# A change to a kernel

A Trainium2 kernel in Tile. Each change is traced through the code before it is run; then its result is given, and at the end why.

## The inputs

From the reference program:

~~~python
kernel_name = 'mk_seq_postln_d1_jaxref_r4_7253f3'
~~~

The reference program's inputs, by name, type and shape:

~~~text
L0_attn_x: float32 [8, 1024, 256]
L0_attn_Wq: float32 [256, 256]
L0_attn_bq: float32 [256]
L0_attn_Wk: float32 [256, 256]
L0_attn_bk: float32 [256]
L0_attn_Wv: float32 [256, 256]
L0_attn_bv: float32 [256]
L0_attn_Wo: float32 [256, 256]
L0_attn_bo: float32 [256]
L0_attn_ln_g: float32 [256]
L0_attn_ln_b: float32 [256]
L0_ffn_ln1_g: float32 [256]
L0_ffn_ln1_b: float32 [256]
L0_ffn_w1: float32 [1024, 256]
L0_ffn_b1: float32 [1024]
L0_ffn_ln2_g: float32 [1024]
L0_ffn_ln2_b: float32 [1024]
L0_ffn_w2: float32 [256, 1024]
L0_ffn_b2: float32 [256]
~~~

## The kernel

This version passes the check below. Parts that the changes do not touch are left out, as marked.

~~~python
from contextlib import ExitStack
import concourse.bass as bass
import concourse.tile as tile
from concourse import mybir
from concourse.masks import make_identity
from concourse._compat import with_exitstack
F32 = mybir.dt.float32
I32 = mybir.dt.int32
F32R = mybir.dt.float32r
AF = mybir.ActivationFunctionType
ALU = mybir.AluOpType
AX = mybir.AxisListType
P = 128
EPS = 1e-5
ROUND = 12582912.0
RSQRT_SEED = float(0x5F3759DF)
@with_exitstack
def attn_ffn_postln_kernel(
    ctx: ExitStack,
    tc: tile.TileContext,
    x: bass.AP,
    wqkv: bass.AP,
    wo: bass.AP,
    w1: bass.AP,
    w2: bass.AP,
    rows: bass.AP,
    cols: bass.AP,
    out: bass.AP,
):
    nc = tc.nc
    B, N, C = x.shape
    HID = w1.shape[1]
    D = 16
    H = C // D
    KC = C // P
    HC = HID // P
    NT = N // P
    G = 4
    NB = NT // G
    TB = G * P
    const = ctx.enter_context(tc.tile_pool(name="const", bufs=1))
    xpool = ctx.enter_context(tc.tile_pool(name="xpool", bufs=1))
    small = ctx.enter_context(tc.tile_pool(name="small", bufs=4))
    big = ctx.enter_context(tc.tile_pool(name="big", bufs=1))
    ps = ctx.enter_context(tc.tile_pool(name="ps", bufs=2, space=bass.MemoryType.PSUM))
# ... lines 46 to 61 stand in the diff
    nc.sync.dma_start(xs[0][:, G:NT, :], x0[:, G:NT, :])
    nc.scalar.dma_start(cols_sb, cols)
    nc.scalar.dma_start(wo_sb, wo.rearrange("(k p) o -> p k o", p=P))
    nc.scalar.dma_start(wqkv_sb[:, :, 2 * C :], w3[:, :, 2 * C :])
    nc.gpsimd.dma_start(
# ... lines 67 to 72 stand in the diff
    ln_g, ln_b = cols_sb[:, 0:2], cols_sb[:, 2:4]
    ln1_g, ln1_b = cols_sb[:, 4:6], cols_sb[:, 6:8]
    ln2_g, ln2_b = cols_sb[:, 8:16], cols_sb[:, 16:24]
    ident = const.tile([P, P], F32, name="ident")
# ... lines 77 to 82 stand in the diff
    nc.gpsimd.affine_select(
        out=mask3, in_=mask3, compare_op=ALU.is_ge, fill=0.0, base=0,
        pattern=[[-D, P // D], [0, D]], channel_multiplier=1,
    )
    nc.gpsimd.affine_select(
        out=mask3, in_=mask3, compare_op=ALU.is_ge, fill=0.0, base=D - 1,
        pattern=[[D, P // D], [0, D]], channel_multiplier=-1,
    )
    def finish_all(steps):
        while True:
            try:
                next(steps)
            except StopIteration as end:
                return end.value
    def rsqrt(v, name):
        n = v.shape[1]
        y = small.tile([P, 2 * NT], F32, tag="ny", name=f"ny_{name}")[:, :n]
        t = small.tile([P, 2 * NT], F32, tag="nt", name=f"nt_{name}")[:, :n]
        yi = y.bitcast(I32)
        nc.vector.tensor_scalar(yi, v.bitcast(I32), 1, None, ALU.logical_shift_right)
        yield
        nc.vector.tensor_scalar(yi, yi, -1.0, RSQRT_SEED, ALU.mult, ALU.add)
        for step in range(3):
            yield
            nc.vector.tensor_tensor(t, y, y, ALU.mult)
            yield
            nc.vector.scalar_tensor_tensor(t, t, -0.5, v, ALU.mult, ALU.mult)
            yield
            nc.vector.scalar_tensor_tensor(y, t, 1.5, y, ALU.add, ALU.mult)
# ... lines 112 to 132 stand in the diff
                yield last
# ... lines 134 to 143 stand in the diff
        nc.vector.tensor_reduce(one, part[:, : n // o], AX.X, ALU.add)
        yield
        total = ps.tile([P, TB], F32, tag="tp", bufs=2, name=f"total_{name}")
        nc.tensor.matmul(total[:, 0:1], ones, one, start=True, stop=True)
        mean = small.tile([P, 1], F32, tag="mean", name=f"mean_{name}")
        nc.vector.tensor_scalar(mean, total[:, 0:1], 1.0 / (P * n), 1e-5, ALU.mult, ALU.max)
# ... lines 150 to 225 stand in the diff
            nc.vector.tensor_scalar(
                wo_c[:, k, :], wo_sb[:, k, :], ln_g[:, k : k + 1], None, ALU.mult
            )
            nc.tensor.matmul(
                pm[:, 0:C], ones, wo_c[:, k, :], start=(k == 0), stop=(k == KC - 1)
            )
        for k in range(KC):
            nc.vector.scalar_tensor_tensor(
                wo_c[:, k, :], pm[:, 0:C], -1.0 / C, wo_c[:, k, :], ALU.mult, ALU.add
            )
    order = ctx.enter_context(tc.manual_schedule())
    blocks = [(b, g) for b in range(B) for g in range(NB)]
    xT, q, qT, ekT, ek, pa = {}, {}, {}, {}, {}, {}
    mb, z, mx, a0, aT, sT, sm = {}, {}, {}, {}, {}, {}, {}
    ys, mvo = {}, {}
    def x_of(i):
        b, g = blocks[i]
        return xs[b][:, g * G : (g + 1) * G, :]
    def turned(dst, src, k, name):
        pt = ps.tile([P, TB], F32, tag="tp", bufs=2, name=name)
        for t in range(G):
            nc.tensor.transpose(pt[:, t * P : (t + 1) * P], src[:, t, k * P : (k + 1) * P], ident)
        nc.scalar.copy(dst, pt)
    def turn_x(i, k):
        if i >= len(blocks):
            return
        if k == 0:
            xT[i] = big.tile([P, KC, TB], F32, tag="xT", bufs=2, name=f"xT_{i}")
        turned(xT[i][:, k, :], x_of(i), k, f"ptx_{i}_{k}")
    def keys(i, c):
        b, g = blocks[i]
        if g == 0 and c == 0:
            mb[b] = small.tile([P, NB, KC], F32, tag="mb", name=f"mb_{b}")
            z[b] = small.tile([P, NB, KC], F32, tag="z", name=f"z_{b}")
        if c == 0:
            mx[i] = small.tile([P, KC], F32, tag="mx", name=f"mx_{i}")
            ekT[i] = []
        pk = ps.tile([P, TB], F32, tag="w", bufs=4, name=f"pk_{i}_{c}")
        for k in range(KC):
            nc.tensor.matmul(
                pk, wqkv_sb[:, k, C + c * P : C + (c + 1) * P], xT[i][:, k, :],
                start=(k == 0), stop=(k == KC - 1),
            )
        nc.vector.tensor_reduce(mx[i][:, c : c + 1], pk, AX.X, ALU.max)
        ekT[i].append(pk)
    def keys_exp(i):
        b, g = blocks[i]
        nb = small.tile([P, KC], F32, tag="nb", name=f"nb_{i}")
        nc.vector.tensor_tensor(mb[b][:, g, :], mx[i], bkv[:, 0:KC], ALU.add)
        more(1)
        nc.vector.tensor_tensor(nb, bkv[:, 0:KC], mb[b][:, g, :], ALU.subtract)
        dst = big.tile([P, KC, TB], F32, tag="ekT", name=f"ekT_{i}")
        for c in range(KC):
            nc.scalar.activation(
                dst[:, c, :], ekT[i][c], AF.Exp, bias=nb[:, c : c + 1],
                accum_out=z[b][:, g, c : c + 1],
            )
        ekT[i] = dst
    def turn_keys(i, t):
        if t == 0:
            ek[i] = big.tile([P, G, C], F32, tag="ek", name=f"ek_{i}")
        pt = ps.tile([P, TB], F32, tag="tp", bufs=2, name=f"pte_{i}_{t}")
        for n in range(2):
            for c in range(KC):
                nc.tensor.transpose(
                    pt[:, (n * KC + c) * P : (n * KC + c + 1) * P],
                    ekT[i][:, c, (t + n) * P : (t + n + 1) * P], ident,
                )
        nc.scalar.copy(ek[i][:, t : t + 2, :].rearrange("p t c -> p (t c)"), pt)
    def queries(i, t):
        if t == 0:
            q[i] = big.tile([P, G, C], F32, tag="q", bufs=2, name=f"q_{i}")
        pq = ps.tile([P, 2, C], F32, tag="w", bufs=4, name=f"pq_{i}_{t}")
        for n in range(2):
            for k in range(KC):
                nc.tensor.matmul(
                    pq[:, n, :], xT[i][:, k, (t + n) * P : (t + n + 1) * P],
                    wqkv_sb[:, k, 0:C], start=(k == 0), stop=(k == KC - 1),
                )
        nc.vector.tensor_tensor(
            q[i][:, t : t + 2, :], pq, bq_b.unsqueeze(1).to_broadcast([P, 2, C]), ALU.add
# ... lines 307 to 309 left out
    def queries_max(i):
        qm = small.tile([P, G * H], F32, tag="qm", bufs=2, name=f"qm_{i}")
        nc.vector.tensor_reduce(qm, heads(i), AX.X, ALU.max)
        nc.gpsimd.tensor_tensor(
            heads(i), heads(i), qm.unsqueeze(2).to_broadcast([P, G * H, D]), ALU.subtract
# ... lines 315 to 317 left out
    def queries_sum(i):
        rq = small.tile([P, G * H], F32, tag="rq", bufs=2, name=f"rq_{i}")
        nc.vector.tensor_reduce(rq, heads(i), AX.X, ALU.add)
        more(1)
        nc.vector.reciprocal(rq, rq)
        nc.gpsimd.tensor_tensor(
            heads(i), heads(i), rq.unsqueeze(2).to_broadcast([P, G * H, D]), ALU.mult
        )
    def turn_queries(i, k):
        if not 0 <= i < len(blocks):
            return
        if k == 0:
            qT[i] = big.tile([P, KC, TB], F32, tag="qT", bufs=3, name=f"qT_{i}")
        turned(qT[i][:, k, :], q[i], k, f"ptq_{i}_{k}")
    def keys_x(i, c):
        if c == 0:
            pa[i] = ps.tile([P, KC, C], F32, tag="w", bufs=4, name=f"pa_{i}")
        for t in range(G):
            nc.tensor.matmul(
                pa[i][:, c, :], ek[i][:, t, c * P : (c + 1) * P], x_of(i)[:, t, :],
                start=(t == 0), stop=(t == G - 1),
            )
    def blocks_sum(b):
        m = small.tile([P, KC], F32, tag="m", name=f"m_{b}")
        nc.vector.tensor_tensor(m, mb[b][:, 0, :], mb[b][:, 1, :], ALU.max)
        e = small.tile([P, NB, KC], F32, tag="e", name=f"e_{b}")
        more(1)
        nc.vector.tensor_tensor(
            e, mb[b], m.unsqueeze(1).to_broadcast([P, NB, KC]), ALU.subtract
        )
        nc.scalar.activation(e, e, AF.Exp)
        return e, m
    def blocks_weights(b, e, m):
        nc.vector.tensor_tensor(z[b], z[b], e, ALU.mult)
        more(1)
        nc.vector.tensor_tensor(m, z[b][:, 0, :], z[b][:, 1, :], ALU.add)
        more(1)
        nc.vector.reciprocal(m, m)
        more(1)
        nc.vector.tensor_tensor(e, e, m.unsqueeze(1).to_broadcast([P, NB, KC]), ALU.mult)
    def first_block(b, e):
        for c in range(KC):
            nc.scalar.activation(
                a0[b][:, c, :], a0[b][:, c, :], AF.Copy, scale=e[:, 0, c : c + 1]
            )
    def second_block(b, e):
        for c in range(KC):
            nc.vector.scalar_tensor_tensor(
                a0[b][:, c, :], pa[2 * b + 1][:, c, :], e[:, 1, c : c + 1], a0[b][:, c, :],
                ALU.mult, ALU.add,
            )
    def state_turn(b):
        pt = ps.tile([P, TB], F32, tag="tp", bufs=2, name=f"pta_{b}")
        for k in range(KC):
            for c in range(KC):
                nc.tensor.transpose(
                    pt[:, (k * KC + c) * P : (k * KC + c + 1) * P],
                    a0[b][:, c, k * P : (k + 1) * P], ident,
                )
        aT[b] = big.tile([P, KC, C], F32, tag="aT", name=f"aT_{b}")
        nc.scalar.copy(aT[b].rearrange("p k c -> p (k c)"), pt)
    def state_values(b):
        pst = ps.tile([P, TB], F32, tag="tp", bufs=2, name=f"pst_{b}")
        sT[b] = big.tile([P, KC, P], F32, tag="sT", name=f"sT_{b}")
        for c in range(KC):
            for k in range(KC):
                nc.tensor.matmul(
                    pst[:, c * P : (c + 1) * P],
                    wqkv_sb[:, k, 2 * C + c * P : 2 * C + (c + 1) * P],
                    aT[b][:, k, c * P : (c + 1) * P], start=(k == 0), stop=(k == KC - 1),
                )
        for c in range(KC):
            nc.vector.scalar_tensor_tensor(
                sT[b][:, c, :], pst[:, c * P : (c + 1) * P], bkv[:, KC + c : KC + c + 1],
                mask, ALU.add, ALU.mult,
            )
    def state_out(b, c):
        if c == 0:
            sm[b] = big.tile([P, KC, P + C], F32, tag="sm", name=f"sm_{b}")
        pm = ps.tile([P, TB], F32, tag="tp", bufs=2, name=f"psm_{b}_{c}")
        s0, m0 = (0, P) if c == 0 else (C, 0)
        nc.tensor.transpose(pm[:, s0 : s0 + P], sT[b][:, c, :], ident)
        nc.tensor.matmul(
            pm[:, m0 : m0 + C], sT[b][:, c, :], wo_c[:, c, :], start=True, stop=True
        )
        nc.scalar.copy(sm[b][:, c, :], pm[:, 0 : P + C])
    def attend(i, t):
        if not 0 <= i < len(blocks):
            return
        b, g = blocks[i]
# ... lines 408 to 414 stand in the diff
                po[:, c * P : c * P + P + C], qT[i][:, c, t * P : (t + 1) * P],
                sm[b][:, c, :], start=(c == 0), stop=(c == KC - 1), skip_group_check=True,
            )
        o = big.tile([P, KC, P], F32, tag="o", bufs=4, name=f"o_{i}_{t}")
        nc.scalar.copy(o, po.rearrange("p (i c) -> p i c", c=P)[:, 0:4:3, :])
        nc.scalar.copy(ys[i][:, t, :], po[:, P : P + C])
        st = small.tile([P, 6], F32, tag="sto", name=f"sto_{i}_{t}")
        def rest():
            nc.vector.bn_stats(st, o.rearrange("p i c -> p (i c)"))
            yield
            nc.vector.bn_aggr(mvo[b][:, g * G + t, :], st)
        soon.append(rest())
    def norm(b, tiles):
        xb, n = xs[b], len(tiles)
        lo, hi = tiles[0], tiles[-1] + 1
        v = small.tile([P, 2 * NT], F32, tag="nv", name=f"nvo_{b}_{lo}")[:, :n]
        nc.vector.tensor_scalar(v, mvo[b][:, lo:hi, 1], EPS, None, ALU.add)
        yield
        rs = yield from rsqrt(v, f"o_{b}_{lo}")
        yield
        mv = small.tile([P, NT, 2], F32, tag="mvy", name=f"mvy_{b}_{lo}")[:, :n, :]
        late = []
        for t in tiles:
            nc.vector.scalar_tensor_tensor(
                xb[:, t, :], ys[2 * b + t // G][:, t % G, :], rs[:, t - lo : t - lo + 1],
                xb[:, t, :], ALU.mult, ALU.add,
            )
            yield
            st = small.tile([P, 6], F32, tag="st", name=f"st_y_{b}_{t}")
            nc.vector.bn_stats(st, xb[:, t, :])
            yield
            nc.vector.bn_aggr(mv[:, t - lo, :], st)
            yield
        v = small.tile([P, 2 * NT], F32, tag="nv", name=f"nvy_{b}_{lo}")[:, : 2 * n]
        nc.vector.tensor_scalar(v[:, :n], mv[:, :, 1], EPS, None, ALU.add)
        yield
        nc.vector.tensor_scalar(v[:, n:], mv[:, :, 1], 1.0 + EPS, EPS * EPS, ALU.mult, ALU.add)
        yield
        rs = yield from rsqrt(v, f"y_{b}_{lo}")
        yield
        sh = small.tile([P, NT], F32, tag="shy", name=f"shy_{b}_{lo}")[:, :n]
        nc.vector.scalar_tensor_tensor(sh, mv[:, :, 0], -1.0, rs[:, :n], ALU.mult, ALU.mult)
        rs2 = rs2_all[:, b * NT + lo : b * NT + hi]
        yield
        nc.vector.tensor_tensor(rs2, rs[:, n:], rs[:, :n], ALU.mult)
        yield
        nc.vector.tensor_tensor(rs2, rs2, v[:, :n], ALU.mult)
        for t in tiles:
# ... lines 463 to 474 stand in the diff
        rs2 = rs2_all[:, b * NT + g * G : b * NT + (g + 1) * G]
        nc.gpsimd.tensor_tensor(
            h0[i], x_of(i), rs2.unsqueeze(2).to_broadcast([P, G, C]), ALU.mult
        )
        nc.gpsimd.dma_start(
            x_of(i), bout.unsqueeze(1).to_broadcast([P, G, C]), accum_op=ALU.add
# ... lines 481 to 557 stand in the diff
                x_t, x_t, rs[:, t : t + 1], sh[:, t : t + 1], ALU.mult, ALU.add
            )
# ... lines 560 to 636 stand in the diff
                while queue and next(queue[0], soon) is soon:
                    queue.pop(0)
                if queue:
                    break
    def apply(n):
        for _ in range(n):
            if applies:
                x_t, sh, rs = applies.pop(0)
                nc.scalar.activation(x_t, x_t, AF.Identity, bias=sh, scale=rs)
    def slot():
        if ffn:
            next(slots, None)
    turn_x(0, 0)
    turn_x(0, 1)
    for i in range(len(blocks) + NB):
        real, ffn = i < len(blocks), i >= len(blocks)
        b, g = i // NB, i % NB
        first = g == 0 and b > 0
        if first:
            second_block(b - 1, e)
        if real:
            keys(i, 0)
        turn_x(i + 1, 0)
        apply(1)
        if first:
            state_turn(b - 1)
        slot()
        if real:
            keys(i, 1)
            keys_exp(i)
        if first:
            state_values(b - 1)
        slot()
        more(4)
        if real:
            queries(i, 0)
        next(prep, None)
        more(4)
        turn_x(i + 1, 1)
        if g == 1 and real:
            e, m = blocks_sum(b)
        if first:
            state_out(b - 1, 0)
            slot()
            state_out(b - 1, 1)
        else:
            attend(i - NB, 0)
        more(4)
        slot()
        if real:
            queries(i, 2)
            more(1)
            queries_max(i)
        if first:
            attend(i - NB, 0)
        more(4)
        if real:
            turn_keys(i, 0)
        if g == 1 and real:
            blocks_weights(b, e, m)
        attend(i - NB, 1)
        next(prep, None)
        more(6)
        slot()
        if real:
            turn_keys(i, 2)
        turn_queries(i - 1, 0)
        attend(i - NB, 2)
        apply(1)
        more(6)
        slot()
        if real:
            queries_exp(i)
            keys_x(i, 0)
        next(prep, None)
        more(6)
        turn_queries(i - 1, 1)
        apply(1)
        if real:
            queries_sum(i)
# ... lines 717 to 719 left out
        if real:
            keys_x(i, 1)
            if g == 0:
                a0[b] = big.tile([P, KC, C], F32, tag="a0", bufs=2, name=f"a0_{b}")
                nc.scalar.copy(a0[b], pa[i])
            nc.gpsimd.dma_start(
                x_of(i), crow.unsqueeze(1).to_broadcast([P, G, C]), accum_op=ALU.add
# ... lines 727 to 730 left out
        if i > 0:
            next(prep, None)
        if b == B:
            later.append(norm(B - 1, range(g * G, (g + 1) * G)))
        elif g == 1 and b > 0:
            later.append(norm(b - 1, range(NT)))
        if i == len(blocks) - 2:
            for _ in prep:
                pass
            next(slots)
    for _ in slots:
        more(8)
        apply(2)
    while soon or later or applies:
        more(1)
        apply(1)
_OUT_SHAPE = (8, 1024, 256)
def kernel(**inputs):
# ... lines 749 to 751 left out
    from concourse import mybir as _mybir
    from concourse.bass_utils import run_bass_kernel_spmd as _run
    a = {name: _np.asarray(v) for name, v in inputs.items()}
    at = {name[len("L0_attn_"):]: v for name, v in a.items() if name.startswith("L0_attn_")}
    ff = {name[len("L0_ffn_"):]: v for name, v in a.items() if name.startswith("L0_ffn_")}
    laid = {
# ... lines 758 to 762 left out
        "rows": _np.concatenate([at["bq"], at["bk"], at["bv"], at["bo"], ff["b2"], ff["b1"]]),
        "cols": _np.concatenate(
            [at["ln_g"], at["ln_b"], ff["ln1_g"], ff["ln1_b"], ff["ln2_g"], ff["ln2_b"]]
# ... lines 766 to 769 left out
    for name, v in laid.items():
        v = _np.ascontiguousarray(v)
        arrays[f"in_{name}_dram"] = v
        args.append(nc.dram_tensor(f"in_{name}_dram", v.shape, _mybir.dt.from_np(v.dtype), kind="ExternalInput").ap())
    args.append(nc.dram_tensor("out_0_dram", _OUT_SHAPE, _mybir.dt.float32, kind="ExternalOutput").ap())
# ... lines 775 to 778 left out
~~~

## The check

Each version is built for the chip and then run in the instruction-level simulator with its race detector on. The run must end, and the outputs must be finite and agree with the reference within bounds. A version can fail by a data race, a semaphore race, a deadlock, NaN or inf, wrong values, a read of memory that it has not written, or a refusal by the build. The simulator fills memory that was never written with NaN and refuses most reads of bytes that still belong to an earlier tile. Tile gives a tile its slot at its first write; tiles of one tag take their slots in the order in which the code first writes them, while other ready work may be reordered; a deadlock over slots is found when the kernel is built.

## Change 1, to the kernel above

~~~diff
--- before.py
+++ after.py
@@ -46,16 +46,17 @@
     wqkv_sb = const.tile([P, KC, 3 * C], F32, name="wqkv_sb")
     wo_sb = const.tile([P, KC, C], F32, name="wo_sb")
     t1 = const.tile([P, KC, HID], F32R, name="t1")
-    t2 = const.tile([P, HC, C], F32R, name="t2")
+    t2 = const.tile([P, HC, C + 2], F32R, name="t2")
     rows_sb = const.tile([P, 3, C], F32, name="rows_sb")
     cols_sb = const.tile([P, cols.shape[1]], F32, name="cols_sb")
     xs = [xpool.tile([P, NT, C], F32, tag=f"x{b}", name=f"x{b}") for b in range(B)]
     x0 = x[0].rearrange("(p t) c -> p t c", p=P)
     w3 = wqkv.rearrange("(k p) o -> p k o", p=P)
     bkv = const.tile([P, 2 * KC], F32, name="bkv")
+    b1 = const.tile([P, HC], F32, name="b1")
     nc.sync.dma_start(xs[0][:, 0:G, :], x0[:, 0:G, :])
     nc.scalar.dma_start(wqkv_sb[:, :, C : 2 * C], w3[:, :, C : 2 * C])
-    with nc.allow_non_contiguous_dma("two vectors of 256"):
+    with nc.allow_non_contiguous_dma("vectors of 512 and 1024"):
         nc.gpsimd.dma_start(bkv, rows[C : 3 * C].rearrange("(i p) -> p i", p=P))
     nc.scalar.dma_start(wqkv_sb[:, :, 0:C], w3[:, :, 0:C])
     nc.gpsimd.dma_start(rows_sb[:, 0, :], rows[0:C].partition_broadcast(P))
@@ -67,6 +68,8 @@
         rows_sb[:, 1:3, :].rearrange("p a c -> p (a c)"),
         rows[3 * C : 5 * C].partition_broadcast(P),
     )
+    with nc.allow_non_contiguous_dma("vectors of 512 and 1024"):
+        nc.gpsimd.dma_start(b1, rows[5 * C :].rearrange("(i p) -> p i", p=P))
     for b in range(1, B):
         nc.sync.dma_start(xs[b], x[b].rearrange("(p t) c -> p t c", p=P))
     bq_b, bo_b, b2_b = rows_sb[:, 0, :], rows_sb[:, 1, :], rows_sb[:, 2, :]
@@ -77,6 +80,9 @@
     make_identity(nc, ident)
     ones = const.tile([P, P], F32, name="ones")
     nc.vector.memset(ones, 1.0)
+    pick = const.tile([2, 2, P], F32, name="pick")
+    for i in range(2):
+        nc.vector.tensor_scalar(pick[:, i, :], ones[:2, :], ident[:2, i : i + 1], None, ALU.mult)
     mask = const.tile([P, P], F32, name="mask")
     nc.gpsimd.memset(mask, 1.0)
     mask3 = mask.rearrange("p (h d) -> p h d", d=D)
@@ -112,21 +118,20 @@
         return y
     gs1 = const.tile([P, KC], F32, name="gs1")
     inv2 = const.tile([P, 1], F32, name="inv2")
-    brow = const.tile([P, HID], F32R, name="brow")
-    ones_r = const.tile([P, P], F32R, name="ones_r")
+    bh = const.tile([P, HC], F32, name="bh")
+    shift = const.tile([P, 1], F32, name="shift")
+    gm = const.tile([P, HC], F32, name="gm")
     g2sum = const.tile([P, C], F32, name="g2sum")
     bout = const.tile([P, C], F32, name="bout")
-    nc.vector.memset(ones_r.bitcast(F32), 1.0)
     def quantise(w, t_sb, inv, name):
-        t_all = t_sb.rearrange("p a b -> p (a b)")
-        n = t_all.shape[1]
+        n = w.shape[0] // P * w.shape[1]
         o = min(w.shape[1], 512)
         def pieces(what):
             for k in range(w.shape[0] // P):
                 for c in range(0, w.shape[1], o):
                     piece = big.tile([P, TB], F32, tag="hA", bufs=4, name=f"{what}_{name}_{k}_{c}")
                     nc.sync.dma_start(piece[:, :o], w[k * P : (k + 1) * P, c : c + o])
-                    yield k * w.shape[1] + c, piece[:, :o]
+                    yield k, c, piece[:, :o]
         def ahead(it):
             last = next(it)
             for piece in it:
@@ -134,10 +139,10 @@
                 last = piece
             yield last
         part = small.tile([P, 8], F32, tag="part", name=f"part_{name}")
-        for i, piece in ahead(pieces("wm")):
+        for i, (k, c, piece) in enumerate(ahead(pieces("wm"))):
             yield
             nc.vector.tensor_reduce(
-                part[:, i // o : i // o + 1], piece, AX.X, ALU.add, apply_absolute_value=True
+                part[:, i : i + 1], piece, AX.X, ALU.add, apply_absolute_value=True
             )
         yield
         one = small.tile([P, 1], F32, tag="one", name=f"one_{name}")
@@ -150,76 +155,77 @@
         scale = small.tile([P, 1], F32, tag="scale", name=f"scale_{name}")
         nc.vector.reciprocal(scale, mean)
         nc.vector.reciprocal(inv, scale)
-        for i, piece in ahead(pieces("wq")):
+        for k, c, piece in ahead(pieces("wq")):
             yield
             nc.vector.tensor_scalar(piece, piece, scale, 1.0, ALU.mult, ALU.min)
             nc.vector.tensor_scalar(piece, piece, -1.0, ROUND, ALU.max, ALU.add)
-            nc.vector.tensor_scalar(t_all[:, i : i + o], piece, ROUND, None, ALU.subtract)
-    def spread(made, cols, vec, name):
-        if not made:
-            made.append(big.tile([P, HC, P], F32, tag="h0", bufs=2, name=f"col_{name}"))
-        for j in cols:
-            nc.vector.tensor_scalar(made[0][:, j, :], ones, vec[:, j : j + 1], None, ALU.mult)
-        return made[0]
+            nc.vector.tensor_scalar(t_sb[:, k, c : c + o], piece, ROUND, None, ALU.subtract)
+    def rows_of(w, vecs, n, name):
+        m = vecs(0).shape[1]
+        pr = ps.tile([P, TB], F32, tag="tp", bufs=2, name=f"pr_{name}")
+        for j in range(n):
+            nc.tensor.matmul(pr[:m, :C], vecs(j), w(j), start=(j == 0), stop=(j == n - 1))
+        row = big.tile([P, TB], F32, tag="hA", bufs=4, name=f"row_{name}")[:m, :C]
+        nc.vector.tensor_copy(row, pr[:m, :C])
+        yield
+        pb = ps.tile([P, 2, C], F32, tag="tp", bufs=2, name=f"pb_{name}")
+        for i in range(m):
+            nc.tensor.matmul(
+                pb[:, i, :], pick[:m, i, :], row, start=(i == 0), stop=(i == m - 1),
+                skip_group_check=True,
+            )
+        return pb
     def prepare1():
         inv1 = const.tile([P, 1], F32, name="inv1")
         yield from quantise(w1, t1, inv1, "w1")
         nc.vector.tensor_scalar(gs1, ln1_g, inv1, None, ALU.mult)
-        sel = const.tile([P, 1], F32, name="sel")
-        nc.vector.tensor_tensor(sel, ident[:, 0:1], ident[:, 1:2], ALU.subtract)
-        for j in range(0, HID, 512):
-            yield
-            b1_b = big.tile([P, TB], F32, tag="hA", bufs=4, name=f"b1_{j}")
-            nc.sync.dma_start(
-                b1_b, rows[5 * C + j : 5 * C + j + TB].partition_broadcast(P)
-            )
-            col = spread([], range(KC), ln1_b, f"1_{j}")
-            yield
-            pb = ps.tile([P, TB], F32, tag="tp", bufs=2, name=f"pb_{j}")
+        yield
+        pb = ps.tile([P, TB], F32, tag="tp", bufs=2, name="pb1")
+        for j in range(HC):
             for k in range(KC):
                 nc.tensor.matmul(
-                    pb, col[:, k, :], t1[:, k, j : j + 512].bitcast(F32),
-                    start=(k == 0), stop=(k == KC - 1),
+                    pb[:, j : j + 1], t1[:, k, j * P : (j + 1) * P].bitcast(F32),
+                    ln1_b[:, k : k + 1], start=(j == 0 and k == 0),
+                    stop=(j == HC - 1 and k == KC - 1), skip_group_check=True,
                 )
-            full = b1_b
-            nc.vector.scalar_tensor_tensor(full, pb, inv1, b1_b, ALU.mult, ALU.add)
-            yield
-            hi = big.tile([P, TB], F32R, tag="hA", bufs=4, name=f"hi_{j}")
-            nc.vector.tensor_copy(hi, full)
-            nc.vector.tensor_scalar(full, full, ident[:, 1:2], None, ALU.mult)
-            nc.vector.scalar_tensor_tensor(
-                brow[:, j : j + 512], hi.bitcast(F32), sel, full, ALU.mult, ALU.add
-            )
+        nc.vector.scalar_tensor_tensor(bh, pb[:, 0:HC], inv1, b1, ALU.mult, ALU.add)
     def prepare2():
         yield from quantise(w2, t2, inv2, "w2")
-        for i, vec in enumerate((ln2_g, ln2_b)):
-            made = []
-            for j in range(0, HC, 2):
+        yield
+        gb = cols_sb[:, 8:24].rearrange("p (v j) -> p v j", v=2)
+        pg = yield from rows_of(
+            lambda j: t2[:, j, :C].bitcast(F32), lambda j: gb[:, :, j], HC, "2"
+        )
+        nc.vector.tensor_copy(g2sum, pg[:, 0, :])
+        nc.vector.scalar_tensor_tensor(bout, pg[:, 1, :], inv2, b2_b, ALU.mult, ALU.add)
+        yield
+        power = const.tile([P, HC], F32, name="power")
+        nc.vector.tensor_scalar(
+            power.bitcast(I32), ln2_g.bitcast(I32), -0x800000, None, ALU.bitwise_and
+        )
+        nc.vector.tensor_scalar(
+            gm.bitcast(I32), ln2_g.bitcast(I32), 0x7FFFFF, 0x3F800000,
+            ALU.bitwise_and, ALU.bitwise_or,
+        )
+        inv = const.tile([P, HC], F32, name="inv_gm")
+        nc.vector.reciprocal(inv, gm)
+        nc.vector.tensor_copy(t2[:, :, C], inv)
+        nc.vector.tensor_tensor(t2[:, :, C + 1], inv, t2[:, :, C].bitcast(F32), ALU.subtract)
+        for j in range(HC):
+            if j % 2 == 0:
                 yield
-                col = spread(made, (j, j + 1), vec, f"2_{i}")
-            yield
-            pg = ps.tile([P, TB], F32, tag="tp", bufs=2, name=f"ps2_{i}")
-            for j in range(HC):
-                nc.tensor.matmul(
-                    pg[:, 0:C], col[:, j, :], t2[:, j, :].bitcast(F32),
-                    start=(j == 0), stop=(j == HC - 1),
-                )
-            if i == 0:
-                nc.vector.tensor_copy(g2sum, pg[:, 0:C])
-            else:
-                nc.vector.scalar_tensor_tensor(bout, pg[:, 0:C], inv2, b2_b, ALU.mult, ALU.add)
+            nc.vector.tensor_scalar(
+                t2[:, j, :C], t2[:, j, :C].bitcast(F32), power[:, j : j + 1], None, ALU.mult
+            )
     rs2_all = const.tile([P, B * NT], F32, name="rs2_all")
     wo_c = const.tile([P, KC, C], F32, name="wo_c")
     crow = const.tile([P, C], F32, name="crow")
     def prepare0():
         yield
-        col = spread([], range(KC), ln_b, "0")
-        pc = ps.tile([P, TB], F32, tag="tp", bufs=2, name="ps_crow")
-        for k in range(KC):
-            nc.tensor.matmul(
-                pc[:, 0:C], col[:, k, :], wo_sb[:, k, :], start=(k == 0), stop=(k == KC - 1)
-            )
-        nc.vector.tensor_tensor(crow, pc[:, 0:C], bo_b, ALU.add)
+        pc = yield from rows_of(
+            lambda k: wo_sb[:, k, :], lambda k: ln_b[:, k : k + 1], KC, "0"
+        )
+        nc.vector.tensor_tensor(crow, pc[:, 0, :], bo_b, ALU.add)
         yield
         pm = ps.tile([P, TB], F32, tag="tp", bufs=2, name="ps_mean")
         for k in range(KC):
@@ -408,7 +414,7 @@
         if g == 0 and t == 0:
             mvo[b] = small.tile([P, NT, 2], F32, tag="mvo", name=f"mvo_{b}")
         if t == 0:
-            ys[i] = big.tile([P, G, C], F32, tag="y", bufs=5, name=f"y_{i}")
+            ys[i] = big.tile([P, G, C], F32, tag="y", bufs=4, name=f"y_{i}")
         po = ps.tile([P, TB], F32, tag="o", bufs=2, name=f"po_{i}_{t}")
         for c in range(KC):
             nc.tensor.matmul(
@@ -463,12 +469,8 @@
             applies.append(
                 (xb[:, t, :], sh[:, t - lo : t - lo + 1], rs[:, t - lo : t - lo + 1])
             )
-    SLOTS = len(blocks) * HC
-    LEAD = HC + 3
-    h0, hT, h, u, pf, mv, rs, sc, ms = {}, {}, {}, {}, {}, {}, {}, {}, {}
-    def halves(hi, lo, src, gain):
-        nc.scalar.activation(hi, src, AF.Copy, scale=gain)
-        nc.vector.scalar_tensor_tensor(lo, src, gain, hi.bitcast(F32), ALU.mult, ALU.subtract)
+    RING = (("xT", 2), ("xT", 2), ("ekT", 1), ("ek", 1), ("q", 2), ("q", 2), ("qT", 3), ("qT", 3), ("qT", 3))
+    h0, hT, ph, u, sq, sums, sn, pf, mv, rs, sc, ms = {}, {}, {}, {}, {}, {}, {}, {}, {}, {}, {}, {}
     def enter(i):
         b, g = blocks[i]
         h0[i] = big.tile([P, G, C], F32, tag="h0", bufs=2, name=f"h0_{i}")
@@ -481,77 +483,117 @@
         )
     def turn_input(i, k):
         if k == 0:
-            tag, bufs = ("xT", 2) if i % 2 == 0 else ("qT", 3)
             hT[i] = [
-                big.tile([P, KC, TB], F32R, tag=tag, bufs=bufs, name=f"hT_{i}_{s}")
-                for s in range(2)
+                big.tile([P, KC, TB], F32R, tag="hA", bufs=4, name=f"hT_{i}_{n}") for n in range(2)
             ]
-        pt = ps.tile([P, TB], F32, tag="tp", bufs=2, name=f"pth_{i}_{k}")
+        pt = ps.tile([P, TB], F32, tag="tp", name=f"pth_{i}_{k}")
         for t in range(G):
             nc.tensor.transpose(
                 pt[:, t * P : (t + 1) * P], h0[i][:, t, k * P : (k + 1) * P], ident
             )
-        halves(hT[i][0][:, k, :], hT[i][1][:, k, :], pt, gs1[:, k : k + 1])
-    def hidden(m):
-        i, t, half = m // HC, m % HC // 2, m % 2
-        if half == 0:
-            if t == 0:
-                h[i] = []
-                mv[i] = small.tile([P, 2 * G, 2], F32, tag="mvh", name=f"mvh_{i}")
-                if i == 0:
-                    nc.vector.memset(mv[i][:, :G, :], 1.0)
-            tag, bufs = ("hA", 4) if i % 2 == 0 else ("y", 5)
-            h[i].append(big.tile([P, HID], F32, tag=tag, bufs=bufs, name=f"h_{i}_{t}"))
-            h[i, t] = small.tile([P, 2], F32, tag="total", name=f"total_{i}_{t}")
-        cols_j = slice(half * 512, (half + 1) * 512)
-        ph = ps.tile([P, TB], F32, tag="w", bufs=4, name=f"ph_{m}")
+        gain, (hi, lo) = gs1[:, k : k + 1], hT[i]
+        nc.scalar.activation(hi[:, k, :], pt, AF.Copy, scale=gain)
+        nc.vector.scalar_tensor_tensor(
+            lo[:, k, :], pt, gain, hi[:, k, :].bitcast(F32), ALU.mult, ALU.subtract
+        )
+    def hidden(n):
+        i, j = n // HC, n % HC
+        tag, bufs = ("w", 4) if i == 0 else (("o", 2), ("o", 2), ("tp", 2))[n % 3]
+        ph[n] = ps.tile([P, TB], F32, tag=tag, bufs=bufs, name=f"ph_{n}")
         for s in range(2):
             for k in range(KC):
                 nc.tensor.matmul(
-                    ph, hT[i][s][:, k, t * P : (t + 1) * P], t1[:, k, cols_j],
-                    start=(s == 0 and k == 0), stop=False,
+                    ph[n], t1[:, k, j * P : (j + 1) * P], hT[i][s][:, k, :],
+                    start=(s == 0 and k == 0), stop=(s == 1 and k == KC - 1),
                 )
-        nc.tensor.matmul(ph, ones_r, brow[:, cols_j], start=False, stop=True)
-        nc.scalar.activation(
-            h[i][t][:, cols_j], ph, AF.Gelu, accum_out=h[i, t][:, half : half + 1]
-        )
-        if half == 1:
-            nc.vector.tensor_scalar(
-                mv[i][:, G + t, 0:1], h[i, t][:, 0:1], h[i, t][:, 1:2], -1.0 / HID,
-                ALU.add, ALU.mult,
-            )
-    def squares(i, t):
-        sq = big.tile([P, HID], F32, tag="sq", name=f"sq_{i}_{t}")
-        nc.scalar.activation(
-            sq, h[i][t], AF.Square, bias=mv[i][:, G + t, 0:1], accum_out=mv[i][:, G + t, 1:2]
-        )
-    def turn(s):
-        i, j = s // HC, s % HC
-        tag, bufs = (("q", 2), ("ekT", 1), ("q", 2), ("ek", 1))[s % 4]
-        u[s] = big.tile([P, 2, TB], F32R, tag=tag, bufs=bufs, name=f"u_{s}")
-        pt = ps.tile([P, TB], F32, tag="tp", bufs=2, name=f"pt2_{s}")
+        nc.scalar.activation(ph[n], ph[n], AF.Gelu, bias=bh[:, j : j + 1])
+        tag, bufs = RING[n % len(RING)]
+        u[n] = big.tile([P, 2, TB], F32R, tag=tag, bufs=bufs, name=f"u_{n}")
+        nc.scalar.activation(u[n][:, 0, :], ph[n], AF.Copy, scale=gm[:, j : j + 1])
+    def lower(n):
+        j = n % HC
+        nc.vector.scalar_tensor_tensor(
+            u[n][:, 1, :], ph[n], gm[:, j : j + 1], u[n][:, 0, :].bitcast(F32),
+            ALU.mult, ALU.subtract,
+        )
+    def squares(n):
+        i, j = n // HC, n % HC
+        sq[n] = big.tile([P, TB], F32, tag="sq", bufs=3, name=f"sq_{n}")
+        nc.scalar.activation(sq[n], ph[n], AF.Square, bias=shift)
+        if j == 1:
+            sums[i] = big.tile([P, TB], F32, tag="sums", bufs=2, name=f"sums_{i}")
+        if j > 0:
+            first = sq[n - 1] if j == 1 else sums[i]
+            nc.gpsimd.tensor_tensor(sums[i], first, sq[n], ALU.add)
+    def sum_squares(i):
+        pq = ps.tile([P, TB], F32, tag="tp", name=f"psq_{i}")
         for t in range(G):
-            nc.tensor.transpose(
-                pt[:, t * P : (t + 1) * P], h[i][t][:, j * P : (j + 1) * P], ident
-            )
-        halves(u[s][:, 0, :], u[s][:, 1, :], pt, ln2_g[:, j : j + 1])
-    def product(s):
-        i, j = s // HC, s % HC
+            nc.tensor.matmul(
+                pq[:, t : t + 1], sums[i][:, t * P : (t + 1) * P], ones[:, 0:1],
+                start=(t == 0), stop=(t == G - 1), skip_group_check=True,
+            )
+        sn[i] = small.tile([P, G], F32, tag="sn", name=f"sn_{i}")
+        nc.vector.tensor_scalar(sn[i], pq[:, 0:G], 1.0 / HID, EPS, ALU.mult, ALU.add)
+    def product(n):
+        i, j = n // HC, n % HC
         if j == 0:
             pf[i] = [
-                ps.tile([P, 2, C], F32, tag="o", bufs=2, name=f"pf_{i}_{n}") for n in range(2)
+                ps.tile([P, C + 2], F32, tag="w", bufs=4, name=f"pf_{i}_{t}") for t in range(G)
             ]
         for t in range(G):
-            for n in range(2):
+            for s in range(2):
                 nc.tensor.matmul(
-                    pf[i][t // 2][:, t % 2, :], u[s][:, n, t * P : (t + 1) * P], t2[:, j, :],
-                    start=(j == 0 and t % 2 == 0 and n == 0),
-                    stop=(j == HC - 1 and n == 1), skip_group_check=True,
+                    pf[i][t], u[n][:, s, t * P : (t + 1) * P], t2[:, j, :],
+                    start=(j == 0 and s == 0), stop=(j == HC - 1 and s == 1),
                 )
-    def finish(i, mean, rs):
+    def scales(i):
+        if i == 0:
+            mv[-1] = small.tile([P, G, 2], F32, tag="mvf", name="mvf_none")
+            nc.vector.memset(mv[-1], 1.0)
+        v = small.tile([P, 2 * G], F32, tag="nv", name=f"nv_f_{i}")
+        nc.vector.tensor_scalar(v[:, :G], mv[i - 1][:, :, 1], EPS, None, ALU.add)
+        yield
+        total = small.tile([P, G], F32, tag="total", name=f"total_{i}")
+        for t in range(G):
+            nc.vector.tensor_copy(total[:, t : t + 1], pf[i][t][:, C : C + 1])
+            yield
+        for t in range(G):
+            nc.vector.tensor_tensor(
+                total[:, t : t + 1], total[:, t : t + 1], pf[i][t][:, C + 1 : C + 2], ALU.add
+            )
+            yield
+        dev = small.tile([P, G], F32, tag="dev", name=f"dev_{i}")
+        nc.vector.tensor_scalar(dev, total, 1.0 / HID, shift, ALU.mult, ALU.add)
+        yield
+        nc.vector.scalar_tensor_tensor(dev, dev, -1.0, dev, ALU.mult, ALU.mult)
+        yield
+        nc.vector.tensor_tensor(v[:, G:], sn[i], dev, ALU.add)
+        yield
+        rs[i] = yield from rsqrt(v, f"f_{i}")
+        yield
+        sc[i] = small.tile([P, G], F32, tag="sc", name=f"sc_{i}")
+        nc.vector.tensor_scalar(sc[i], rs[i][:, G:], inv2, None, ALU.mult)
+        yield
+        ms[i] = small.tile([P, G], F32, tag="ms", name=f"ms_{i}")
+        nc.vector.scalar_tensor_tensor(ms[i], total, -1.0 / HID, sc[i], ALU.mult, ALU.mult)
+    def output(i, t):
+        x_t = x_of(i)[:, t, :]
+        nc.vector.scalar_tensor_tensor(
+            x_t, pf[i][t][:, :C], sc[i][:, t : t + 1], x_t, ALU.mult, ALU.add
+        )
+    def add_mean(i, t):
+        x_t = x_of(i)[:, t, :]
+        nc.vector.scalar_tensor_tensor(x_t, g2sum, ms[i][:, t : t + 1], x_t, ALU.mult, ALU.add)
+    def result_stats(i, t):
+        if t == 0:
+            mv[i] = small.tile([P, G, 2], F32, tag="mvf", name=f"mvf_{i}")
+        st = small.tile([P, 6], F32, tag="st", name=f"st_f_{i}_{t}")
+        nc.vector.bn_stats(st, x_of(i)[:, t, :])
+        nc.vector.bn_aggr(mv[i][:, t, :], st)
+    def finish(i, rs):
         b, g = blocks[i]
         sh = small.tile([P, G], F32, tag="sh", name=f"sh_{i}")
-        nc.vector.scalar_tensor_tensor(sh, mean, -1.0, rs, ALU.mult, ALU.mult)
+        nc.vector.scalar_tensor_tensor(sh, mv[i][:, :, 0], -1.0, rs, ALU.mult, ALU.mult)
         for t in range(G):
             x_t = x_of(i)[:, t, :]
             nc.gpsimd.tensor_scalar(
@@ -560,77 +602,76 @@
         nc.sync.dma_start(
             out[b].rearrange("(p t) c -> p t c", p=P)[:, g * G : (g + 1) * G, :], x_of(i)
         )
-    def add_mean(i, t):
-        x_t = x_of(i)[:, t, :]
-        nc.vector.scalar_tensor_tensor(x_t, g2sum, ms[i][:, t : t + 1], x_t, ALU.mult, ALU.add)
-    def result_stats(i, t):
-        if i == len(blocks) - 1 and t == 0:
-            mv[i + 1] = small.tile([P, 2 * G, 2], F32, tag="mvh", name=f"mvh_{i + 1}")
-        st = small.tile([P, 6], F32, tag="st", name=f"st_f3_{i}_{t}")
-        nc.vector.bn_stats(st, x_of(i)[:, t, :])
-        nc.vector.bn_aggr(mv[i + 1][:, t, :], st)
-    def norms(s):
-        i, j = s // HC, s % HC
-        if j in (0, 1) and i > 0:
-            result_stats(i - 1, 2 * j)
-            result_stats(i - 1, 2 * j + 1)
-        if i == len(blocks):
-            return
-        if j == 2:
-            v = small.tile([P, 2 * G], F32, tag="nv", name=f"nv_f_{i}")
-            nc.vector.tensor_scalar(v[:, :G], mv[i][:, :G, 1], EPS, None, ALU.add)
-            nc.vector.tensor_scalar(v[:, G:], mv[i][:, G:, 1], 1.0 / HID, EPS, ALU.mult, ALU.add)
-            rs[i] = finish_all(rsqrt(v, f"f_{i}"))
-        if j == 3:
-            if i > 0:
-                finish(i - 1, mv[i][:, :G, 0], rs[i][:, :G])
-            sc[i] = small.tile([P, G], F32, tag="sc", name=f"sc_{i}")
-            nc.vector.tensor_scalar(sc[i], rs[i][:, G:], inv2, None, ALU.mult)
-            ms[i] = small.tile([P, G], F32, tag="ms", name=f"ms_{i}")
-            nc.vector.tensor_tensor(ms[i], sc[i], mv[i][:, G:, 0], ALU.mult)
-        if j in (4, 5):
-            add_mean(i, 2 * j - 8)
-            add_mean(i, 2 * j - 7)
-    def outputs(i):
-        for t in range(G):
-            x_t = x_of(i)[:, t, :]
-            nc.vector.scalar_tensor_tensor(
-                x_t, pf[i][t // 2][:, t % 2, :], sc[i][:, t : t + 1], x_t, ALU.mult, ALU.add
-            )
-    def ffn_slots():
+    def ffn_units():
+        CHUNKS = len(blocks) * HC
+        held = small.tile([P, HC], F32, tag="held", bufs=1, name="held")
+        one = small.tile([P, 1], F32, tag="one", name="one_shift")
+        made = iter(range(CHUNKS))
+        todo = []
+        def H():
+            n = next(made, None)
+            if n is not None:
+                hidden(n)
+            if todo:
+                squares(todo.pop(0))
+            if n is not None:
+                todo.append(n)
+            return n
         enter(0)
         yield
+        nc.scalar.activation(held, bh, AF.Gelu, accum_out=one)
         turn_input(0, 0)
         turn_input(0, 1)
-        for s in range(-LEAD, SLOTS):
-            yield
-            m = s + LEAD
-            if m < SLOTS:
-                if m % HC == 0 and m // HC + 1 < len(blocks):
-                    enter(m // HC + 1)
-                hidden(m)
-                if m % HC in (5, 6) and m // HC + 1 < len(blocks):
-                    turn_input(m // HC + 1, m % HC - 5)
-            if 0 <= s + 2 < SLOTS:
-                turn(s + 2)
-            if m % 2 == 0 and 2 <= m < SLOTS + 2:
-                squares((m - 2) // HC, (m - 2) % HC // 2)
-            if s >= 0:
-                norms(s)
-                product(s)
-                if s % HC == HC - 1:
-                    outputs(s // HC)
-        norms(SLOTS)
-        norms(SLOTS + 1)
+        enter(1)
+        yield
+        pk = ps.tile([P, TB], F32, tag="tp", name="pshift")
+        nc.tensor.matmul(pk[:, 0:1], ones, one, start=True, stop=True)
+        nc.vector.tensor_scalar(shift, pk[:, 0:1], -1.0 / HID, None, ALU.mult)
+        low = None
+        for n in range(7):
+            new = H()
+            yield
+            if low is not None:
+                lower(low)
+            low = new
+            if n in (3, 5):
+                turn_input(1, (n - 3) // 2)
+        for i in range(len(blocks)):
+            p = iter(range(i * HC, (i + 1) * HC))
+            for what in "PPHePHPaPHbPHsPcHPdHHH":
+                if what == "P":
+                    product(next(p))
+                elif what == "H":
+                    new = H()
+                    if low is not None:
+                        lower(low)
+                    low = new
+                elif what == "e" and i + 2 < len(blocks):
+                    enter(i + 2)
+                elif what in "ab" and i + 2 < len(blocks):
+                    turn_input(i + 2, "ab".index(what))
+                elif what == "s":
+                    sum_squares(i)
+                elif what == "d":
+                    finish_all(scales(i))
+                    if i > 0:
+                        finish(i - 1, rs[i][:, :G])
+                    for t in range(G):
+                        output(i, t)
+                    for t in range(G):
+                        add_mean(i, t)
+                    for t in range(G):
+                        result_stats(i, t)
+                yield
         last = len(blocks) - 1
         v = small.tile([P, 2 * NT], F32, tag="nv", name="nv_last")[:, :G]
-        nc.vector.tensor_scalar(v, mv[last + 1][:, :G, 1], EPS, None, ALU.add)
-        finish(last, mv[last + 1][:, :G, 0], finish_all(rsqrt(v, "last")))
+        nc.vector.tensor_scalar(v, mv[last][:, :, 1], EPS, None, ALU.add)
+        finish(last, finish_all(rsqrt(v, "last")))
     def preparations():
         yield from prepare0()
         yield from prepare1()
         yield from prepare2()
-    prep, soon, later, applies, slots = preparations(), [], [], [], ffn_slots()
+    prep, soon, later, applies, slots = preparations(), [], [], [], ffn_units()
     def more(n):
         for _ in range(n):
             for queue in (soon, later):
~~~

### Trace

1. Hunks in order.
 - `t2` widens to C+2 columns. `b1` is added with its gpsimd DMA from `rows[5 * C :]`.
 - `pick` [2,2,P] is built from `ones[:2]` and `ident[:2]`.
 - `brow` and `ones_r` go; `bh`, `shift` and `gm` come.
 - `quantise` yields (k, c, piece) and writes `t_sb[:, k, c : c + o]`.
 - `spread` becomes `rows_of` (PSUM `tp`, SBUF `hA`). `prepare0/1/2` are rewritten.
 - `ys` goes from 5 to 4 buffers of tag `y`.
 - The FFN is rewritten: `hT` in `hA`; `ph` in `w` for block 0, then in `o`,`o`,`tp`; `u` in a ring of nine slots; `sq` 3, `sums` 2; `pf` as four `w` tiles.
 - `ffn_units` replaces `ffn_slots`.

2. Sizes. `_OUT_SHAPE` is (8, 1024, 256): B=8, C=256, KC=2, NT=8, NB=2, so 16 blocks. `ln2_g` is `cols_sb[:, 8:16]`, eight columns, so HC=8 and HID=1024. PSUM tags: tp 2 + w 4 + o 2 = 8 banks. `pf` is 258 fp32 = 1032 bytes, within one bank. Each `ph` is 512 fp32, one bank.

3. Does SBUF grow? `sq` plus `sums` take 6144+4096 against 4096 before, +6144. `y` loses 4096, `brow` 4096 and `ones_r` 512; `pick` adds 1024 and `t2` 64. The `hA` slot was already 4096 bytes through `h` and stays so. The net is below the passing version, so space closes.

4. Preparation. `w.shape[0] // P * w.shape[1]` is 2*1024=2048 for w1 and 8*256=2048 for w2, the earlier n. For w1, o=512 gives 4 pieces; for w2, o=256 gives 8. `part` has 8 columns and `part[:, : n // o]` reads 4 or 8, all written. `pick[:, i, :]` row p is ident[p,i], so the matmul with `row` selects row i onto all partitions. `pb` holds 2*256 fp32, one bank; its second group has start=False in columns whose bits the first start cleared, so it overwrites, as the Trainium skill's PSUM page states. `pb1` similarly has start only at j=0,k=0, each further column overwriting once and then adding. These close.

5. Are the extra `t2` columns written before use? `rows_of` reads `t2[:, j, :C]`; columns C and C+1 are written in `prepare2` from `inv`, and the split puts the residual in C+1. At i == 14, `for _ in prep: pass` drains the preparation before `next(slots)`, so every write precedes `product`. `gm` keeps sign out and mantissa with exponent 0, `power` keeps sign and exponent; the product gives the gain. Closed.

6. Does `ys` with four buffers hold? `ys[i]` is first written in trip i+2. `norm(b)` is queued at the end of trip 2b+3, and `ys[2b+4]` is written from trip 2b+6, two trips later, each issuing over 25 steps through `more`. The reads of `ys` are within roughly the first 36 steps of `norm`. That fits.

7. Ring of `u`, period nine. Seven H come first, then the string "PPHePHPaPHbPHsPcPHdHHH", which holds eight P and eight H. In block 0: P0 P1, H7, P2, H8, P3 P4, H9 (slot of u[0], already consumed), P5, H10 (u[1]), P6 P7, H11, then H12 to H14 (u[3] to u[5]). Each predecessor's product precedes it in the code. In block 15 the first H makes 127 and the second only lowers 127, before P127. The ring closes.

8. `sq` and `sums`. `squares` runs one H behind. At 's' of block 0, H10 has issued, so squares reach 9 and sums[0] is complete at 7; sums[1] began with square 9 and takes the second buffer. Closed.

9. Tag `w` in the FFN. `hidden` has `tag, bufs = ("w", 4) if i == 0 else ...` with `i, j = n // HC, n % HC`. The first loop is `for n in range(7)`, giving ph[0] to ph[6] in `w`. Their last readers (gelu, copy, `lower`, `squares`) do not involve `pf`; lower(6) and squares(6) are however issued in the next H. Then the string starts with P: product(0) creates four `pf[0]` tiles in `w` and writes all four in its `for t in range(G)`.

10. Can those four be written at all? ph[3] to ph[6] are the last four `w` tiles. ph[6] is still to be read by lower(6) and squares(6), issued only in H7. The fourth `pf` tile takes the slot of ph[6], so TensorE waits in product(0). H7 issues hidden(7) on TensorE behind it. squares(6) follows `hidden(7)` on ScalarE, whose Gelu needs ph[7]'s matmuls, which stand behind product(0) on TensorE. That is already a closed cycle if the issue order is kept, as `tc.manual_schedule()` suggests.

11. Does the cycle depend on issue order? Suppose ph[6] is freed. All four `w` slots then belong to pf[0][0..3]. The third letter, H, calls hidden(7): 7 // 8 = 0, so ph[7] is again a `w` tile, first written after the `pf` tiles. A slot comes free only after the last access of a `pf[0]` tile, which is `output(0, t)` at letter 'd'. That is behind product(7), which reads u[7], which is the Copy of ph[7]. So ph[7] waits on a release that needs ph[7], on any order allowed for slots of one tag.

12. Does another line free `w`? Earlier users `pk`, `pq`, `pa` belong to real blocks, finished by then; they add no fifth slot. Chunks 8 and up use `o` and `tp`, so only chunk 7 is caught.

13. Forecast: operands, space and indices raise nothing that ends the run sooner. Chunk 7 asking for a fifth `w` bank while block 0's four accumulators are live is certain on every schedule, and it appears when slots are assigned, before any value is computed. The expected end is a deadlock found by the build.

Verdict before the run: it deadlocks (chance of passing: 4 in 100).

### Result

The version deadlocked.

~~~text
DeadlockException: Deadlock detected!
Tile pf_0_3_3194 (needed by I-3201, InstMatmult from kernel.py::545) is waiting for a slot of tag 'w' of pool 'ps' (bufs=4); all of that tag's slots are held by pf_0_0_3191, pf_0_1_3192, pf_0_2_3193, ph_6_3179.
If the tiles on a line above must be live at the same time, raise bufs= for their tag or give some of them another tag.
  line 816, in kernel: with _tile.TileContext(nc) as tc:
~~~

## Trying a fix

Step 10 found it: `pf_0_3` waits for a `w` slot while `pf_0_0` to `pf_0_2` and `ph_6` hold all four. Step 11's `ph[7]` would wait next. The `i == 0` test must stop at chunk 5, whose readers all precede `product(0)`.

~~~diff
--- before.py
+++ after.py
@@ -499,5 +499,5 @@
     def hidden(n):
         i, j = n // HC, n % HC
-        tag, bufs = ("w", 4) if i == 0 else (("o", 2), ("o", 2), ("tp", 2))[n % 3]
+        tag, bufs = ("w", 4) if n < 6 else (("o", 2), ("o", 2), ("tp", 2))[n % 3]
         ph[n] = ps.tile([P, TB], F32, tag=tag, bufs=bufs, name=f"ph_{n}")
         for s in range(2):
~~~

`squares(5)` and `lower(5)` stand before `product(0)`, so the four `pf_0` tiles can take `w`. Chunks 6 and 7 take `o`, and `squares(6)` frees the first in H7. The new risk is `po` of the last `attend` calls sharing `o`: one of its two slots stays free between those H steps. Bank counts do not change. Left-out `slot()` calls, and faults hidden in the rewritten FFN, such as `u[8]` meeting `qT[15]`, keep some doubt. Chance of passing: 83 in 100.

The patched version passed the check.

The pass confirms that the patch cures the fault: each tile of the cycle now gets its slot; the patched version was not run on a chip. Chunks 6 and 7 give up two `w` slots and share `o` with `po`. The forecast's "`squares(6)` frees the first in H7" is incomplete: `lower(6)` reads `ph[6]` too, later in that step. Its doubt about left-out `slot()` calls was a guess.

## Why change 1 failed

The deciding rule is Tile's: a tile takes its slot at its first write, tiles of one tag in code order, and a slot comes free only after the last access to the tile that holds it. A last reader that itself waits for the waiting write, by data or by issue order, can never free it. Here `squares(6)` stands on ScalarE behind the Gelu of chunk 7, whose matmuls stand on TensorE behind `product(0)`. Before the change, `ph` used only `w` and the `pf` accumulators only `o`, so neither waited on the other's slots.

On a chip. The build stops while the instructions are being ordered, so no program exists and nothing reaches a chip.

The trace in hindsight. The forecast of a deadlock was right. Steps 9 and 10 decided it: `product(0)` wants four `w` tiles while `ph[6]` still awaits `lower(6)` and `squares(6)`.

Step 12 is false where it says "only chunk 7 is caught": chunk 6 is caught first. Step 13 repeats it with "Chunk 7 asking for a fifth `w` bank": the waiting tile is `pf_0_3`, and `ph[7]` is never reached. The chunk 7 cycle of step 11 follows from the code, but no run shows it alone; the patched version lacks it, since `n < 6` moves chunk 7 to `o`. Step 7 is false where it says that the second H of block 15 only lowers 127: that H also runs `squares(127)`, which does not affect the ring.

The pass of the patched version settles space, the `u` ring, the preparations and `ys` with four buffers for the check.

To carry over. When a pipelined producer shares a tag with a group of accumulators, count at the group's first write which older tiles still have a reader issued later in the code, deferred helpers such as `lower` and `squares` included. Then count the producer's next tiles against slots the group holds to its end.
